# A change to a kernel

A Trainium2 kernel in raw Bass. Each change is traced through the code before it is run; then its result is given, and at the end why.

## The inputs

From the reference program:

~~~python
kernel_name = 'mk_perceiver_d2_seqx_r4_2e2080'
~~~

The reference program's inputs, by name, type and shape:

~~~text
x: float32 [1, 256, 512]
ctx_2048: float32 [1, 4096, 512]
L0_xattn_Wq: float32 [512, 512]
L0_xattn_Wk: float32 [512, 512]
L0_xattn_Wv: float32 [512, 512]
L0_attn_Wq: float32 [512, 512]
L0_attn_bq: float32 [512]
L0_attn_Bq: float32 [16, 512]
L0_attn_Aq: float32 [512, 16]
L0_attn_Wk: float32 [512, 512]
L0_attn_bk: float32 [512]
L0_attn_Bk: float32 [16, 512]
L0_attn_Ak: float32 [512, 16]
L0_attn_Wv: float32 [512, 512]
L0_attn_bv: float32 [512]
L0_attn_Bv: float32 [16, 512]
L0_attn_Av: float32 [512, 16]
L0_attn_Wo: float32 [512, 512]
L0_attn_bo: float32 [512]
L0_attn_Bo: float32 [16, 512]
L0_attn_Ao: float32 [512, 16]
L0_ffn_gate_w: float32 [16, 512]
L0_ffn_w_gate: float32 [16, 512, 352]
L0_ffn_w_up: float32 [16, 512, 352]
L0_ffn_w_down: float32 [16, 352, 512]
L0_ffn_ws_gate: float32 [512, 704]
L0_ffn_ws_up: float32 [512, 704]
L0_ffn_ws_down: float32 [704, 512]
L1_xattn_wq: float32 [512, 512]
L1_xattn_bq: float32 [512]
L1_xattn_wkv: float32 [1024, 512]
L1_xattn_bkv: float32 [1024]
L1_xattn_wp: float32 [512, 512]
L1_xattn_bp: float32 [512]
L1_attn_wq: float32 [512, 512]
L1_attn_wk: float32 [512, 128]
L1_attn_wv: float32 [512, 128]
L1_attn_wo: float32 [512, 512]
L1_ffn_wg: float32 [32, 512]
L1_ffn_w1: float32 [32, 512, 192]
L1_ffn_v1: float32 [32, 512, 192]
L1_ffn_w2: float32 [32, 192, 512]
~~~

## The kernel

This version passes the check below. Parts that the changes do not touch are left out, as marked.

~~~python
from contextlib import ExitStack
import concourse.bass as bass
import numpy as np
from concourse import mybir
F32 = mybir.dt.float32
F32R = mybir.dt.float32r
F16 = mybir.dt.float16
BF16 = mybir.dt.bfloat16
ALU = mybir.AluOpType
ACT = mybir.ActivationFunctionType
AX = mybir.AxisListType.X
P = 128
D = 512
NC = D // P
L = 256
# ... lines 16 to 22 left out
def stage_setup(nc, ctx, A):
# ... lines 24 to 33 left out
    g.step, g.var_ready, g.rstd_ready, g.normed, g.turned = (
        ctx.enter_context(nc.semaphore("norm_" + n)) for n in ("step", "var_ready", "rstd_ready", "normed", "turned"))
    loaded = ctx.enter_context(nc.semaphore("x_loaded"))
    cleared = ctx.enter_context(nc.semaphore("ident_cleared"))
    made = ctx.enter_context(nc.semaphore("ident_made"))
    with nc.semaphore("first_of_stages") as first:
        g.stage_semaphores = range(first.num, 256)
    with nc.Block() as block:
        @block.sync
        def _(sp):
            sp.dma_start(g.x[:, :, :], A["x"]).then_inc(loaded, 16)
            sp.wait_ge(loaded, 16)
# ... lines 46 to 56 left out
def stage_layernorm(nc, g, tag):
    with ExitStack() as ctx:
# ... lines 59 to 64 left out
        with nc.Block() as block:
# ... lines 66 to 98 left out
            def _(act):
                act.wait_ge(g.turned, 2 * i + 2)
                act.activation(g.xnT[:, 2:4, :].rearrange("p c n -> p (c n)"), g.bank[1][:, :], ACT.Copy)
# ... lines 102 to 113 left out
def stage_cross0_queries(nc, g, A, q_pad):
    with ExitStack() as ctx:
        def sb(name, shape, dt):
            return ctx.enter_context(nc.sbuf_tensor("q0_" + name, shape, dt))
        def sem(name):
            return ctx.enter_context(nc.semaphore("q0_" + name))
# ... lines 120 to 126 left out
        w_loaded, projected, squared, summed, powered, step, stacked, turned, qstep, pad_cleared = (
            sem(n) for n in ("w_loaded", "projected", "squared", "summed", "powered", "step", "stacked",
                             "turned", "qstep", "pad_cleared"))
        with nc.Block() as block:
            @block.sync
            def _(sp):
                sp.dma_start(w[:, :, :], A["x0_wqT"]).then_inc(w_loaded, 16)
# ... lines 134 to 142 left out
            def _(pe):
                pe.wait_ge(w_loaded, 16)
# ... lines 145 to 159 left out
            def _(act):
# ... lines 161 to 164 left out
                for b in range(4):
                    act.wait_ge(turned, b + 1)
                    v = g.bank[2 + b][:, :].bitcast(F16).rearrange("p (a n) -> p a n", a=4)
                    act.activation(q_pad[0:64, 4 * b:4 * b + 4, 0:L], v[0:64], ACT.Copy)
# ... lines 169 to 201 left out
def split_weights(nc, g, tag, src, raw, hi, lo, n):
    with ExitStack() as ctx:
        loaded = [ctx.enter_context(nc.semaphore(f"{tag}loaded{u}")) for u in range(2)]
        rounded = ctx.enter_context(nc.semaphore(tag + "rounded"))
        split = ctx.enter_context(nc.semaphore(tag + "split"))
        with nc.Block() as block:
            @block.sync
            def _(sp):
                for i in range(n):
                    if i >= 2:
                        sp.wait_ge(split, i - 1)
                    sp.dma_start(raw[:, i % 2, :], src[:, i, :]).then_inc(loaded[i % 2], 16)
            @block.scalar
            def _(act):
                for i in range(n):
                    act.wait_ge(loaded[i % 2], 16 * (i // 2 + 1))
                    act.activation(hi[:, i, :], raw[:, i % 2, :], ACT.Copy).then_inc(rounded, 1)
# ... lines 219 to 228 left out
def stage_cross0(nc, g, A):
    with ExitStack() as ctx:
        def sb(name, shape, dt):
            return ctx.enter_context(nc.sbuf_tensor("x0_" + name, shape, dt))
        def sem(name):
            return ctx.enter_context(nc.semaphore("x0_" + name))
# ... lines 235 to 275 left out
        with nc.Block() as block:
# ... lines 277 to 285 left out
            def _(pool):
# ... lines 287 to 292 left out
                turns(pool, lambda T, u, prep, split: rms(T + 1) if prep else None)
            @block.tensor
            def _(pe):
# ... lines 296 to 333 left out
                def body(T, u, prep, split):
                    for j in range(XP):
# ... lines 336 to 343 left out
                        if prep and j in K_AT:
                            project(T + 1, 1 - u, K_AT.index(j), 0)
                        if prep and j in V_AT:
# ... lines 347 to 349 left out
                    if prep:
# ... lines 351 to 353 left out
                    if prep:
# ... lines 355 to 357 left out
            def _(act):
# ... lines 359 to 361 left out
                def take_values(n, s):
                    act.wait_ge(v_projected, n + 1)
                    act.activation(vals[:, s, :, 0:XHD], v_bank[:, :].rearrange("p (h d) -> p h d", d=XHD),
                                   ACT.Copy).then_inc(vals_ready, 1)
                def take_keys(n, s):
                    act.wait_ge(turned_b, n + 1)
                    act.activation(keysT[:, s, XP // 2:XP, :].rearrange("p a n -> p (a n)"),
                                   v_bank[:, :].bitcast(F16), ACT.Copy).then_inc(keys_b_ready, 1)
                act.sem_inc(probs_ready, SCORE_BANKS)
# ... lines 371 to 373 left out
                def body(T, u, prep, split):
                    for j in range(XP):
# ... lines 376 to 379 left out
                        if prep and j == 4:
                            act.wait_ge(k_summed, T + 1)
                            square(T + 1)
                    if prep:
# ... lines 384 to 387 left out
            def _(dve):
# ... lines 389 to 419 left out
                dve.sem_inc(pv_done, PROB_SLOTS)
# ... lines 421 to 424 left out
                def body(T, u, prep, split):
# ... lines 426 to 428 left out
                    if prep:
# ... lines 430 to 433 left out
        with nc.Block() as block:
            @block.scalar
            def _(act):
                for b in range(4):
                    act.activation(oT[:, 2 * b:2 * b + 2, :].rearrange("p a n -> p (a n)"), g.bank[b][:, :],
                                   ACT.Copy).then_inc(oT_ready, 1)
# ... lines 440 to 465 left out
def attention_core(nc, g, tag, pairs, scale, q_of, k_of, pv_of, mask, outT):
    LAG, S_BANKS, SLOTS = 3, 4, 4
    items = pairs * NT
    with ExitStack() as ctx:
        def sb(name, shape, dt):
            return ctx.enter_context(nc.sbuf_tensor(tag + name, shape, dt))
        def sem(name):
            return ctx.enter_context(nc.semaphore(tag + name))
# ... lines 474 to 484 left out
        with nc.Block() as block:
# ... lines 486 to 546 left out
            def _(act):
# ... lines 548 to 556 left out
                def take(i):
# ... lines 558 to 561 left out
                    act.activation(probsT[:, p % 2, :, :, t * P:(t + 1) * P],
                                   g.bank[4 + t][:, :].rearrange("p (k a n) -> p k a n", k=NT, a=2),
                                   ACT.Copy).then_inc(probsT_ready, 1)
# ... lines 565 to 570 left out
                act.activation(outT[:, 2:4, :].rearrange("p c n -> p (c n)"), g.bank[7][:, :], ACT.Copy)
A_H, A_HD, RANK, LORA = 16, 32, 16, 0.5
def stage_attn0(nc, g, A):
    with ExitStack() as ctx:
        def sb(name, shape, dt):
            return ctx.enter_context(nc.sbuf_tensor("a0_" + name, shape, dt))
        def sem(name):
            return ctx.enter_context(nc.semaphore("a0_" + name))
# ... lines 579 to 587 left out
        w_loaded = [sem("w_loaded_" + n) for n in names]
# ... lines 589 to 591 left out
        with nc.Block() as block:
            @block.sync
            def _(sp):
                sp.dma_start(down[:, :, :, :], A["a0_down"]).then_inc(down_loaded, 16)
                sp.dma_start(up[:, :, :], A["a0_up"]).then_inc(up_loaded, 16)
                for n in range(4):
                    sp.dma_start(w[n][:, :, :], A["a0_w" + names[n] + "T"]).then_inc(w_loaded[n], 16)
# ... lines 599 to 603 left out
            def _(pe):
# ... lines 605 to 612 left out
                for n in range(2):
                    pe.wait_ge(w_loaded[n], 16)
# ... lines 615 to 620 left out
                pe.wait_ge(w_loaded[2], 16)
# ... lines 622 to 643 left out
            def _(act):
                act.wait_ge(q_done, 1)
                for b in range(2):
                    act.activation(qT[:, 2 * b:2 * b + 2, :].rearrange("p c n -> p (c n)"), g.bank[4 + b][:, :],
                                   ACT.Copy)
                act.wait_ge(v_done, 1)
                for t in range(NT):
                    act.activation(v[:, t, :], g.bank[t][:, :], ACT.Copy)
# ... lines 652 to 662 left out
        with nc.Block() as block:
            @block.tensor
            def _(pe):
# ... lines 666 to 669 left out
                pe.wait_ge(w_loaded[3], 16)
# ... lines 671 to 686 left out
def stage_attn1(nc, g, A):
    with ExitStack() as ctx:
        def sb(name, shape, dt):
            return ctx.enter_context(nc.sbuf_tensor("a1_" + name, shape, dt))
        def sem(name):
            return ctx.enter_context(nc.semaphore("a1_" + name))
# ... lines 693 to 705 left out
        with nc.Block() as block:
# ... lines 707 to 721 left out
            def _(pe):
                for n, (w, loaded, done) in enumerate(((wq, wq_loaded, q_done), (wk, wk_loaded, k_done))):
                    pe.wait_ge(loaded, 16)
# ... lines 725 to 745 left out
            def _(act):
                act.wait_ge(q_done, 1)
                for b in range(2):
                    act.activation(qT[:, 2 * b:2 * b + 2, :].rearrange("p c n -> p (c n)"), g.bank[4 + b][:, :],
                                   ACT.Copy, scale=B_HD ** -0.5)
                act.wait_ge(v_cleared, 1)
                act.wait_ge(v_done, 1)
                for t in range(NT):
                    act.activation(v[:, t, :, 1, :], g.bank[t][:, 0:P].rearrange("p (h d) -> p h d", d=B_HD),
                                   ACT.Copy)
# ... lines 756 to 789 left out
    after(dve.tensor_reduce(grid, src, AX, ALU.max, apply_absolute_value=True))
# ... lines 791 to 796 left out
def stage_cross1(nc, g, A):
    with ExitStack() as ctx:
        def sb(name, shape, dt, c=ctx):
            return c.enter_context(nc.sbuf_tensor("x1_" + name, shape, dt))
        def sem(name):
            return ctx.enter_context(nc.semaphore("x1_" + name))
# ... lines 803 to 809 left out
        with ExitStack() as c1:
# ... lines 811 to 822 left out
            with nc.Block() as block:
# ... lines 824 to 833 left out
                def _(dve):
# ... lines 835 to 840 left out
                    dve.sem_inc(x_rounded, 1)
                    dve.wait_ge(wq_loaded, 16)
                    for m in range(NC):
                        n = rounded(wq[:, m, :], 2 + m)
                        dve.sem_inc(wq_rounded, 1)
# ... lines 846 to 862 left out
                    for m in range(NC):
                        n = rounded(wp[:, m, :], 6 + m)
                        dve.sem_inc(wp_rounded, 1)
# ... lines 866 to 892 left out
                def _(act):
                    for b in range(2):
                        act.wait_ge(x_turned, b + 1)
                        act.activation(xqT[:, 2 * b:2 * b + 2, :].rearrange("p c n -> p (c n)"), g.bank[b][:, :],
                                       ACT.Copy).then_inc(x_copied, 1)
                    for i, dst in enumerate((wqT, wpT)):
                        for c in range(NC):
                            act.wait_ge(w_turned, NC * i + c + 1)
                            act.activation(dst[:, c, :], g.bank[4 + c][:, :], ACT.Copy).then_inc(w_copied, 1)
        with ExitStack() as c2:
# ... lines 903 to 923 left out
            with nc.Block() as block:
# ... lines 925 to 943 left out
                def _(pe):
# ... lines 945 to 967 left out
                    def body(k, u, prep, more):
                        pe.wait_ge(keys_hi_ready, 2 * k + 2)
                        for i in range(2 * UNITS * STEPS):
# ... lines 971 to 974 left out
                            if prep:
# ... lines 976 to 979 left out
                def _(act):
                    act.sem_inc(unit_taken, UNITS)
                    def take(n, s, u, w, stored):
# ... lines 983 to 990 left out
                        else:
                            act.activation(vals[:, bass.ds(2 * n + w - 2, 1), :].rearrange("p a n -> p (a n)"),
                                           g.bank[4 + w][:, :], ACT.Copy).then_inc(unit_taken, 1)
                        if w == 2:
                            act.wait_ge(unit_taken, UNITS * n + UNITS + 2)
                            act.activation(keys_hi[:, u, :, s * 2 * P:(s + 1) * 2 * P], keys[:, s, :, :],
                                           ACT.Copy).then_inc(keys_hi_ready, 1)
                    def body(k, u, prep, more):
                        if prep:
# ... lines 1000 to 1008 left out
                def _(dve):
                    def split(n, s, loaded):
                        dve.wait_ge(ctx_loaded[s], loaded)
# ... lines 1012 to 1015 left out
                    def body(k, u, prep, more):
                        for i in range(32):
                            if prep and i == 1:
                                dve.wait_ge(unit_done, UNITS * (2 * k + 2))
                                split(2 * k + 3, 1, 16 * (k + 2))
                            if more and i == 18:
# ... lines 1022 to 1026 left out
                    dve.sem_inc(scores_read, BANKS)
# ... lines 1028 to 1034 left out
        with ExitStack() as c3:
            peak = sb("peak", [P, NT, Y_H], F32, c3)
            diag = sb("diag", [P, Y_H, NT, P], F32R, c3)
            with nc.Block() as block:
# ... lines 1039 to 1055 left out
                def _(act):
                    for p in range(Y_PAIRS):
                        act.wait_ge(spread_done, p + 1)
                        act.activation(shift[:, 2 * p:2 * p + 2, :].rearrange("p a n -> p (a n)"),
                                       g.bank[p][:, :], ACT.Copy)
        with ExitStack() as c4:
# ... lines 1062 to 1079 left out
            with nc.Block() as block:
# ... lines 1081 to 1091 left out
                def _(pool):
# ... lines 1093 to 1097 left out
                    def body(T, u, first, prep):
                        if prep:
# ... lines 1100 to 1103 left out
                def _(dve):
                    def split(T, u, loaded):
                        dve.wait_ge(k_loaded[u], loaded)
# ... lines 1107 to 1110 left out
                    def body(T, u, first, prep):
                        for p in range(Y_PAIRS):
# ... lines 1113 to 1118 left out
                            if prep and p == 1:
                                split(T + 1, 1 - u, 16 if first else 8 * (T + 1 - (1 - u)) + 16)
                    dve.sem_inc(s_shifted, 4)
# ... lines 1122 to 1124 left out
                def _(act):
                    def body(T, u, first, prep):
# ... lines 1127 to 1132 left out
                    act.sem_inc(probs_ready, RING)
                    turns(act, body)
                @block.tensor
                def _(pe):
# ... lines 1137 to 1150 left out
                    def body(T, u, first, prep):
# ... lines 1152 to 1165 left out
                    pe.sem_inc(pv_done, RING)
# ... lines 1167 to 1173 left out
        with ExitStack() as c5:
# ... lines 1175 to 1187 left out
            with nc.Block() as block:
# ... lines 1189 to 1193 left out
                def _(act):
                    for dst, b in ((oT, 4), (sT, 6)):
                        for i in range(2):
                            act.activation(dst[:, 2 * i:2 * i + 2, :].rearrange("p a n -> p (a n)"),
                                           g.bank[b + i][:, :], ACT.Copy).then_inc(acc_taken, 1)
                    for b in range(2):
                        act.wait_ge(o_turned, b + 1)
                        act.activation(oqT[:, 2 * b:2 * b + 2, :].rearrange("p c n -> p (c n)"), g.bank[4 + b][:, :],
                                       ACT.Copy).then_inc(o_taken, 1)
# ... lines 1203 to 1227 left out
                def _(dve):
# ... lines 1229 to 1244 left out
                    for t in range(NT):
# ... lines 1246 to 1248 left out
                        dve.sem_inc(rounded, 1)
                    for t in range(NT):
                        dve.wait_ge(projected, t + 1)
                        dve.tensor_tensor(g.x[:, t, :], g.x[:, t, :], g.bank[6 + t][:, :], ALU.add)
def stage_moe(nc, g, A, tag, experts, best, hidden, shared, normalise):
    total = experts + shared
    widths = [min(P, hidden - f) for f in range(0, hidden, P)]
    FC = len(widths)
    FULL = sum(w == P for w in widths)
    PAD = 8 - best
    with ExitStack() as ctx:
        def sb(name, shape, dt, c=ctx):
            return c.enter_context(nc.sbuf_tensor(tag + name, shape, dt))
        def sem(name):
            return ctx.enter_context(nc.semaphore(tag + name))
        x_hi = sb("x_hi", [P, NC, L], F32R)
        x_lo = sb("x_lo", [P, NC, L], F32R)
        route = sb("route", [P, NT, total], F32)
        gu_raw = sb("gu_raw", [P, 2, NC, 2 * hidden], F32)
        gu_hi = sb("gu_hi", [P, 2, NC, 2 * hidden], F32R)
        gu_lo = sb("gu_lo", [P, 2, NC, 2 * hidden], F32R)
        dn_raw = sb("dn_raw", [P, 2, FC, D], F32)
        dn_hi = sb("dn_hi", [P, 2, FC, D], F32R)
        dn_lo = sb("dn_lo", [P, 2, FC, D], F32R)
        with ExitStack() as c1:
            gate = sb("gate", [P, NC, experts], F32, c1)
            scores = sb("scores", [P, NT, experts + PAD], F32, c1)
            marked = sb("marked", [P, NT, experts + PAD], F32, c1)
            top = sb("top", [P, NT, 8], F32, c1)
            stat = sb("stat", [P, NT, 4], F32, c1)
            gate_loaded, logits_ready, shift_ready, exps_ready, step, x_rounded = (sem(n) for n in (
                "gate_loaded", "logits_ready", "shift_ready", "exps_ready", "step", "x_rounded"))
            with nc.Block() as block:
                @block.sync
                def _(sp):
                    sp.dma_start(gate[:, :, :], A[tag + "gate"]).then_inc(gate_loaded, 16)
                @block.tensor
                def _(pe):
                    pe.wait_ge(gate_loaded, 16)
                    for t in range(NT):
                        for c in range(NC):
                            last = pe.matmul(g.bank[t][:, 0:experts], g.xnT[:, c, t * P:(t + 1) * P],
                                             gate[:, c, :], start=(c == 0), stop=(c == NC - 1))
                    last.then_inc(logits_ready, 1)
                @block.scalar
                def _(act):
                    act.activation(x_hi[:, :, :], g.xnT[:, :, :], ACT.Copy).then_inc(x_rounded, 1)
                    act.wait_ge(shift_ready, 1)
                    for t in range(NT):
                        act.activation(scores[:, t, 0:experts], g.bank[t][:, 0:experts], ACT.Exp,
                                       bias=stat[:, t, 0:1], accum_out=stat[:, t, 1:2]).then_inc(exps_ready, 1)
                @block.vector
                def _(dve):
                    n = 0
                    def after(ins):
                        nonlocal n
                        ins.then_inc(step, 1)
                        n += 1
                        dve.wait_ge(step, n)
                    if shared:
                        dve.memset(route[:, :, experts:total], 1.0)
                    if PAD:
                        dve.memset(scores[:, :, experts:experts + PAD], 2.0)
                    dve.wait_ge(logits_ready, 1)
                    for t in range(NT):
                        after(dve.tensor_reduce(top[:, t, 0:1], g.bank[t][:, 0:experts], AX, ALU.max))
                    last = dve.tensor_scalar(stat[:, :, 0:1], top[:, :, 0:1], -1.0, None, ALU.mult)
                    last.then_inc(shift_ready, 1)
                    dve.wait_ge(exps_ready, NT)
                    after(dve.reciprocal(stat[:, :, 2:3], stat[:, :, 1:2]))
                    for t in range(NT):
                        s = scores[:, t, 0:experts]
                        after(dve.tensor_scalar(s, s, stat[:, t, 2:3], None, ALU.mult))
                        after(dve.max(top[:, t, :], scores[:, t, :]))
                        after(dve.match_replace(marked[:, t, :], top[:, t, :], scores[:, t, :], -1.0))
                        after(dve.scalar_tensor_tensor(out=route[:, t, 0:experts], in0=marked[:, t, 0:experts],
                                                       scalar=0.0, in1=s, op0=ALU.is_lt, op1=ALU.mult))
                        if normalise:
                            r = route[:, t, 0:experts]
                            after(dve.tensor_reduce(stat[:, t, 3:4], r, AX, ALU.add))
                            after(dve.reciprocal(stat[:, t, 3:4], stat[:, t, 3:4]))
# ... lines 1330 to 1337 stand in the diff
        gu_rounded, w_rounded, gu_split, w_split, gu_done, silu_ready, h_ready, h_rounded, h_split, y_done, y_added = (
            sem(n) for n in ("gu_rounded", "w_rounded", "gu_split", "w_split", "gu_done", "silu_ready", "h_ready",
                             "h_rounded", "h_split", "y_done", "y_added"))
        LOADS = 3 if FULL < FC else 2
        gu_bank, y_bank = g.bank[0:FC], g.bank[4:8]
        def turns(eng, body):
            with eng.Fori(0, total // 2 - 1) as i:
                body(2 * i, 0, True, True)
                body(2 * i + 1, 1, True, True)
            body(total - 2, 0, True, False)
            body(total - 1, 1, False, False)
        with nc.Block() as block:
            @block.sync
            def _(sp):
                def load(e, u):
                    sp.dma_start(gu_raw[:, u, :, :], A[tag + "gu"][e]).then_inc(w_loaded[u], 16)
                    d = A[tag + "down"][e]
                    sp.dma_start(dn_raw[:, u, 0:FULL, :],
                                 d[0:FULL * P].rearrange("(f p) n -> p f n", p=P)).then_inc(w_loaded[u], 16)
                    if FULL < FC:
                        sp.dma_start(dn_raw[0:widths[-1], u, FULL, :], d[FULL * P:hidden]).then_inc(w_loaded[u], 16)
                load(0, 0)
                load(1, 1)
                with sp.Fori(0, total // 2 - 1) as i:
                    for u in range(2):
                        sp.wait_ge(w_split, 2 * i + u + 1)
                        load(2 * i + u + 2, u)
            def down_parts(b, u):
                yield b[:, u, 0:FULL, :]
                if FULL < FC:
# ... lines 1368 to 1396 stand in the diff
                def split_up(e, u, c):
                    dve.wait_ge(gu_rounded, NC * e + c + 1)
                    dve.tensor_tensor(gu_lo[:, u, c, :], gu_raw[:, u, c, :], gu_hi[:, u, c, :].bitcast(F32),
                                      ALU.subtract).then_inc(gu_split, 1)
                def split_down(e, u):
                    dve.wait_ge(w_rounded, e + 1)
                    for lo, raw, hi in zip(down_parts(dn_lo, u), down_parts(dn_raw, u), down_parts(dn_hi, u)):
                        last = dve.tensor_tensor(lo, raw, hi.bitcast(F32), ALU.subtract)
                    last.then_inc(w_split, 1)
# ... lines 1406 to 1424 stand in the diff
                        split_up(e, e, c)
                    split_down(e, e)
                    if e == 0:
# ... lines 1428 to 1442 stand in the diff
            def _(pe):
                def up(e, u):
                    for f, w in enumerate(widths):
# ... lines 1446 to 1452 stand in the diff
                            for c in range(NC):
                                last = product3(pe, o, [b[:, u, c, at:at + w] for b in (gu_hi, gu_lo)],
                                                [b[:, c, :] for b in (x_hi, x_lo)], c == 0, c == NC - 1)
                        last.then_inc(gu_done, 1)
                def down(e, u):
                    pe.wait_ge(w_split, e + 1)
                    pe.wait_ge(h_split, FC * e + FC)
                    for t in range(NT):
                        pe.wait_ge(y_added, 2 * e + t + 1)
                        for f, w in enumerate(widths):
                            last = product3(pe, y_bank[2 * u + t][:, :],
                                            [b[0:w, u, f, t * P:(t + 1) * P] for b in (h_hi, h_lo)],
                                            [b[0:w, u, f, :] for b in (dn_hi, dn_lo)], f == 0, f == FC - 1)
                        last.then_inc(y_done, 1)
                up(0, 0)
                def body(e, u, prep, more):
                    if prep:
                        up(e + 1, 1 - u)
                    down(e, u)
                turns(pe, body)
def stage_moe0(nc, g, A):
    stage_moe(nc, g, A, "m0_", 16, 2, 352, 2, False)
def stage_moe1(nc, g, A):
    stage_moe(nc, g, A, "m1_", 32, 8, 192, 0, True)
STAGES = {"x0": stage_cross0, "a0": stage_attn0, "m0": stage_moe0,
          "x1": stage_cross1, "a1": stage_attn1, "m1": stage_moe1}
def perceiver(nc, A, out, stages=tuple(STAGES)):
    with ExitStack() as ctx:
        g = stage_setup(nc, ctx, A)
        for name in stages:
            stage_layernorm(nc, g, "ln_" + name + "_")
            STAGES[name](nc, g, A)
        stage_finish(nc, ctx, g, out)
def chunked(w):
    return np.ascontiguousarray(w.reshape(-1, P, w.shape[-1]).transpose(1, 0, 2))
def lay_out(inputs):
    a = {k: np.asarray(v) for k, v in inputs.items()}
    ctx_rows = a["ctx_2048"][0]
    out = {
        "x": np.ascontiguousarray(a["x"][0].reshape(NT, P, D).transpose(1, 0, 2)),
        "ctxT": np.ascontiguousarray(ctx_rows.reshape(MT, P, NC, P).transpose(0, 3, 2, 1).reshape(MT, P, D)),
        "x0_wqT": chunked(a["L0_xattn_Wq"].T),
    }
    kv = np.concatenate([a["L0_xattn_Wk"], a["L0_xattn_Wv"]], axis=0)
    out["x0_wkvT"] = chunked(np.concatenate([kv[0::2], kv[1::2]], axis=0).T)
    out["a0_down"] = np.ascontiguousarray(np.stack([chunked(a[f"L0_attn_B{n}"].T) for n in "qkvo"], axis=2))
    out["a0_up"] = np.ascontiguousarray(np.stack(
        [np.concatenate([a[f"L0_attn_A{n}"].T, a[f"L0_attn_b{n}"][None]], axis=0) for n in "qkvo"], axis=1))
    for n in "qkvo":
        out[f"a0_w{n}T"] = chunked(a[f"L0_attn_W{n}"].T)
    out["a1_wq"] = chunked(a["L1_attn_wq"])
    wk = a["L1_attn_wk"].reshape(D, B_KV, 1, B_HD)
    out["a1_wk"] = chunked(np.broadcast_to(wk, (D, B_KV, B_H // B_KV, B_HD)).reshape(D, D))
    out["a1_wv"] = chunked(a["L1_attn_wv"])
    out["a1_wo"] = chunked(a["L1_attn_wo"])
    out["rows16"] = np.ascontiguousarray(np.repeat(np.eye(8, dtype=np.float32), B_HD, axis=0))
    out["ctxT2"] = np.ascontiguousarray(ctx_rows.reshape(MT // 2, 2 * P, NC, P).transpose(0, 3, 2, 1))
    out["x1_wq"] = chunked(a["L1_xattn_wq"])
    out["x1_wp"] = chunked(a["L1_xattn_wp"])
    out["x1_wkvT"] = chunked(a["L1_xattn_wkv"].T)
    out["x1_bias"] = np.ascontiguousarray(
        np.stack([a["L1_xattn_bq"], a["L1_xattn_bkv"][:D]]).reshape(2, NC, P).transpose(2, 0, 1))
    out["x1_bv"] = np.ascontiguousarray(np.broadcast_to(a["L1_xattn_bkv"][None, D:], (P, D)))
    out["x1_bp"] = np.ascontiguousarray(a["L1_xattn_bp"][None])
    def experts(tag, gate, wg, wu, wd):
        out[tag + "gate"] = chunked(gate.T)
        gu = np.concatenate([wg, wu], axis=2)
        out[tag + "gu"] = np.ascontiguousarray(gu.reshape(gu.shape[0], NC, P, -1).transpose(0, 2, 1, 3))
        out[tag + "down"] = np.ascontiguousarray(wd)
    def halves(w, axis):
        return np.stack(np.split(w, 2, axis=axis))
    experts("m0_", a["L0_ffn_gate_w"],
            np.concatenate([a["L0_ffn_w_gate"], halves(a["L0_ffn_ws_gate"], 1)]),
            np.concatenate([a["L0_ffn_w_up"], halves(a["L0_ffn_ws_up"], 1)]),
            np.concatenate([a["L0_ffn_w_down"], halves(a["L0_ffn_ws_down"], 0)]))
    experts("m1_", a["L1_ffn_wg"], a["L1_ffn_w1"], a["L1_ffn_v1"], a["L1_ffn_w2"])
    return out
def kernel(**inputs):
    import concourse.bacc as bacc
    from concourse.bass_utils import run_bass_kernel_spmd
# ... lines 1533 to 1540 left out
~~~

## The check

Each version is built for the chip and then run in the instruction-level simulator with its race detector on. The run must end, and the outputs must be finite and agree with the reference within bounds. A version can fail by a data race, a semaphore race, a deadlock, NaN or inf, wrong values, a read of memory that it has not written, or a refusal by the build. The simulator fills memory that was never written with NaN and refuses most reads of bytes that still belong to an earlier tile. The race detector takes semaphore waits and drains, with what follows from them, as order. Queue order serves between TensorE's matmuls and transposes, except in the row-tile case below; on another engine it does not order a compute instruction's write after an earlier compute instruction's read, whatever the distance. It also counts as data races, when nothing orders them, two engines on one PSUM bank and 32-partition quadrant, reads included; two matmuls from different row tiles of one tiling mode into one bank and quadrant; and two Pool instructions in which different Q7 cores both read or both write the same 16 partitions, the cores being counted from each operand's start partition. A wait on an engine's compute instruction covers its earlier compute instructions. Most reads of SBUF or PSUM bytes last written under another tensor's name are refused, padding included.

## Change 1, to the kernel above

~~~diff
--- before.py
+++ after.py
@@ -1330,8 +1330,8 @@
                             after(dve.tensor_scalar(r, r, stat[:, t, 3:4], None, ALU.mult))
                     dve.wait_ge(x_rounded, 1)
                     dve.tensor_tensor(x_lo[:, :, :], g.xnT[:, :, :], x_hi[:, :, :].bitcast(F32), ALU.subtract)
-        silu = sb("silu", [P, 2, L], F32)
-        h = sb("h", [P, 2, L], F32)
+        silu = sb("silu", [P, FC, L], F32)
+        h = sb("h", [P, FC, L], F32)
         h_hi = sb("h_hi", [P, 2, FC, L], F32R)
         h_lo = sb("h_lo", [P, 2, FC, L], F32R)
         w_loaded = [sem("w_loaded0"), sem("w_loaded1")]
@@ -1368,29 +1368,38 @@
                     yield b[0:widths[-1], u, FULL, :]
             @block.scalar
             def _(act):
-                def round_weights(e, u, loaded):
-                    act.wait_ge(w_loaded[u], loaded)
-                    for c in range(NC):
-                        act.activation(gu_hi[:, u, c, :], gu_raw[:, u, c, :], ACT.Copy).then_inc(gu_rounded, 1)
+                def round_up(u, c):
+                    act.activation(gu_hi[:, u, c, :], gu_raw[:, u, c, :], ACT.Copy).then_inc(gu_rounded, 1)
+                def round_down(u):
                     for dst, src in zip(down_parts(dn_hi, u), down_parts(dn_raw, u)):
                         last = act.activation(dst, src, ACT.Copy)
                     last.then_inc(w_rounded, 1)
                 def activate(e, f):
                     act.wait_ge(gu_done, FC * e + f + 1)
                     act.wait_ge(h_ready, FC * e + f + 1)
-                    act.activation(silu[0:widths[f], f % 2, :], gu_bank[f][0:widths[f], 0:L],
+                    act.activation(silu[0:widths[f], f, :], gu_bank[f][0:widths[f], 0:L],
                                    ACT.Silu).then_inc(silu_ready, 1)
-                round_weights(0, 0, 16 * LOADS)
-                round_weights(1, 1, 16 * LOADS)
+                for e in range(2):
+                    act.wait_ge(w_loaded[e], 16 * LOADS)
+                    for c in range(NC):
+                        round_up(e, c)
+                    round_down(e)
                 for f in range(FC):
                     activate(0, f)
                 def body(e, u, prep, more):
-                    if prep:
-                        for f in range(FC):
+                    if more:
+                        act.wait_ge(w_loaded[u], 8 * LOADS * (e - u) + 32 * LOADS)
+                        act.wait_ge(gu_done, FC * e + FC)
+                        for c in range(2):
+                            round_up(u, c)
+                    for f in range(FC):
+                        if prep:
                             activate(e + 1, f)
+                        if more and f < 2:
+                            round_up(u, 2 + f)
                     if more:
                         act.wait_ge(y_done, 2 * e + 2)
-                        round_weights(e + 2, u, 8 * LOADS * (e - u) + 32 * LOADS)
+                        round_down(u)
                 turns(act, body)
             @block.vector
             def _(dve):
@@ -1406,19 +1415,19 @@
                 def hide(e, u, f):
                     w = widths[f]
                     dve.wait_ge(silu_ready, FC * e + f + 1)
-                    dve.tensor_tensor(h[0:w, f % 2, :], silu[0:w, f % 2, :], gu_bank[f][0:w, L:2 * L],
+                    dve.tensor_tensor(h[0:w, f, :], silu[0:w, f, :], gu_bank[f][0:w, L:2 * L],
                                       ALU.mult).then_inc(h_ready, 1)
-                    dve.wait_ge(h_ready, FC * e + f + 1 + 2)
-                    dve.tensor_copy(h_hi[0:w, u, f, :], h[0:w, f % 2, :]).then_inc(h_rounded, 1)
+                    dve.wait_ge(h_ready, FC * e + f + 1 + FC)
+                    dve.tensor_copy(h_hi[0:w, u, f, :], h[0:w, f, :]).then_inc(h_rounded, 1)
                     dve.wait_ge(h_rounded, FC * e + f + 1)
-                    dve.tensor_tensor(h_lo[0:w, u, f, :], h[0:w, f % 2, :], h_hi[0:w, u, f, :].bitcast(F32),
+                    dve.tensor_tensor(h_lo[0:w, u, f, :], h[0:w, f, :], h_hi[0:w, u, f, :].bitcast(F32),
                                       ALU.subtract).then_inc(h_split, 1)
                 def add(e, u, t):
                     dve.wait_ge(y_done, 2 * e + t + 1)
                     dve.scalar_tensor_tensor(out=g.x[:, t, :], in0=y_bank[2 * u + t][:, :],
                                              scalar=route[:, t, bass.ds(e, 1)], in1=g.x[:, t, :], op0=ALU.mult,
                                              op1=ALU.add).then_inc(y_added, 1)
-                dve.sem_inc(h_ready, 2)
+                dve.sem_inc(h_ready, FC)
                 dve.sem_inc(y_added, 4)
                 for e in range(2):
                     for c in range(NC):
@@ -1428,15 +1437,18 @@
                         for f in range(FC):
                             hide(0, 0, f)
                 def body(e, u, prep, more):
-                    if prep:
-                        for f in range(FC):
+                    if more:
+                        for c in range(2):
+                            split_up(e + 2, u, c)
+                    for f in range(FC):
+                        if prep:
                             hide(e + 1, 1 - u, f)
+                        if more and f < 2:
+                            split_up(e + 2, u, 2 + f)
                     for t in range(NT):
                         dve.wait_ge(y_added, 2 * e + t + 3)
                         add(e, u, t)
                     if more:
-                        for c in range(NC):
-                            split_up(e + 2, u, c)
                         split_down(e + 2, u)
                 turns(dve, body)
             @block.tensor
@@ -1446,7 +1458,7 @@
                         if f == 0:
                             pe.wait_ge(gu_split, NC * e + NC)
                         if not (isinstance(e, int) and e == 0):
-                            pe.wait_ge(h_ready, FC * (e - 1) + f + 3)
+                            pe.wait_ge(h_ready, FC * e + f + 1)
                         for half in range(2):
                             o = gu_bank[f][0:w, half * L:(half + 1) * L]
                             at = half * hidden + f * P
~~~

### Trace

1. Hunks in order.
 - `silu` and `h` grow from `[P, 2, L]` to `[P, FC, L]`.
 - ACT: `round_weights` is divided into `round_up(u, c)` and `round_down(u)`. `silu` is indexed by `f`. In `body`, the `w_loaded` wait and a new `gu_done` wait come first, up-rounding is interleaved with `activate`, and `round_down` stays after `y_done`.
 - DVE: `hide` uses slot `f`, and the `h_ready` bias goes from 2 to FC. `split_up(e + 2, …)` moves ahead of and between the hides. `split_down` stays last.
 - PE: the `h_ready` wait in `up` becomes `FC * e + f + 1`.

2. Shapes. For m0, hidden is 352, so widths are 128, 128, 96. FC=3, FULL=2, LOADS=3, total=18. For m1, hidden is 192, so widths are 128, 64. FC=2, FULL=1, LOADS=3, total=32. Growth is 1 KiB per tensor in m0 and none in m1. The stage's second-phase tensors in m0 sum to 8192+144+67584+36864+6144+12288 = 131216 bytes per partition. That leaves over 75 KiB under the usable 208 KiB, against which 2 KiB is small. The globals are partly unseen.

3. Does the `h_ready` arithmetic hold at every user? `dve.sem_inc(h_ready, FC)` gives 3, and the product of `hide(e, f)` brings it to FC+FC*e+f+1. DVE's own wait is `FC * e + f + 1 + FC`, exactly its own product. PE's `up(e, f)` waits for FC*e+f+1, which is the product of `hide(e-1, f)`. For m0, `up(1, 0)` waits for 4 = 3 + first hide. The old form waited for 3 = 2+1, the same event. ACT's `activate(e, f)` waits for FC*e+f+1, again `hide(e-1, f)`, the last reader of `silu` slot `f`. At e=0 the waits 1, 2, 3 are all met by the bias. At m0's last expert, e=17, f=2, the wait is 54 = 3+48+3, `hide(16, 2)`. In m1 with FC=2, e=1, f=1, it is 4 = 2+2, `hide(0, 1)`. The counts agree.

4. Can PE overwrite `gu_bank[f]` under a reader? `hide(e-1, f)` reads the upper half and starts only after `silu_ready`, so the ACT read of the lower half is finished as well. The increment sits on the multiply itself. The ACT/DVE pair on one bank is ordered by `dve.wait_ge(silu_ready, FC * e + f + 1)`. No bank collision.

5. Does DVE overwrite `h[f]` while its earlier subtract still reads it? Queue order does not serve here. After the subtract of `hide(e, 0)` comes the product of `hide(e, 1)` and its own `h_ready` wait, which covers the earlier subtract. The subtract of the last `f` is followed by the product of `hide(e+1, 0)` and its wait, before `hide(e+1, FC-1)` writes that slot. With FC at least 2 in both stages, every reuse has such a wait in between. Read after write inside `hide` has the `h_ready` and `h_rounded` waits.

6. Is `h_hi[:, 1-u, f]` free when `hide(e+1, 1-u, f)` writes it? Its reader is `down(e-1, 1-u)`. DVE ran `add(e-1, 1-u, 1)` in the previous body, and that waited for `y_done` at 2(e-1)+2. Closed; `h_lo` likewise.

7. The early rounding: does `round_up(u, c)` for expert e+2 overwrite `gu_hi` that PE or DVE still reads? ACT waits `gu_done, FC * e + FC`, the last matmul of `up(e)`, so all of PE's reads of `gu_hi[u]` are done. DVE's reads in `split_up(e)` precede, since `up(e)` waited for `gu_split` at NC*e+NC. For e=0 that is `gu_done` 3 and `gu_split` 4.

8. Is the data there? The `w_loaded[u]` target is 8*LOADS*(e-u)+32*LOADS. For m0 e=0 it is 96 = two sets of 3×16; at e=2 it is 144, three sets; at e=15, u=1 it is 336+96 = 432, nine sets of 48, for expert 17 as slot 1's ninth. This covers `dn_raw` too, so the later `round_down` needs no second wait. No increment of a further set can come early: load e+4 waits for `w_split` e+3, which follows both roundings of e+2.

9. Is `gu_lo[u]` free for the moved `split_up(e + 2, u, c)`? It waits `gu_rounded` at NC*(e+2)+c+1. ACT issued that rounding after `gu_done` for `up(e)`, so PE's reads of `gu_lo[u]` are finished. Rounding order: eight in the preamble, then 9, 10, 11, 12 in body 0. DVE at e=0 waits for 9, 10, then 11, 12. The chunk indices match: 0, 1 first, 2 after f=0, 3 after f=1. With FC=2 both interleaved chunks still happen.

10. Down side: `dn_hi[u]` is rewritten after `y_done` 2e+2, with `down(e)` finished. `dn_lo[u]` is rewritten after `add(e)` waited on the same. The DMA over `gu_raw[u]` and `dn_raw[u]` waits for `w_split` e+1. The last down subtract follows the four up subtracts on DVE and the `w_rounded` wait, whose ACT instruction follows the four up copies. That order survives the split.

11. Could the new order deadlock? ACT body e first needs load e+2, hence `w_split` e+1. For e=0 that is the preamble's `split_down(0)`. For e=1 it is `split_down(1)`, which needs only preamble rounding and `hide(0)`, whose activations precede. For e=2 it is `split_down(2)`, the end of DVE body 0. That needs `w_rounded` 3 from the end of ACT body 0 and `y_done` 2 from `down(0)`. All are earlier than ACT body 2. The `gu_done` wait is already met, since `activate(e, FC-1)` waited for the same value.

12. DVE body e now stands at `split_up(e+2)` before the hides. ACT supplies chunks 0 and 1 before its first `activate(e+1)`. PE's `up(e+1)` needs `split_up(e+1)` and `hide(e, f)`, both from DVE body e-1. PE before that needs `down(e-1)`: `w_split` e, `h_split` FC*e and adds of e-3, all already issued. Then `activate(e+1, 0)`, `round_up` 2, `activate(e+1, 1)`, `round_up` 3 feed DVE in the same order it waits. No cycle. In the tail, body total-2 has `more` false: only activations, hides, adds. Body total-1 does only the adds, and ACT does nothing.

13. Can the early `gu_split` increments confuse PE? PE's wait in `up(e+1)` is NC*(e+1)+NC, met by `split_up(e+1, 3)`. Larger values come later from the same in-order engine and cannot meet it first. `gu_rounded` is likewise ACT only, and `h_ready` DVE only.

14. Values and operands: the same copies, subtractions and products are performed, in the same dtypes. Slot 2 of `silu` and `h` is written and read on partitions 0:96 only, so no unwritten bytes are read. `h` and `silu` start on partition 0, so the quadrant rule for two SBUF inputs is kept.

15. Weighing: no fault is found. The riskiest new access is ACT's early write of `gu_hi[:, u, c, :]` for expert e+2, closed by `act.wait_ge(gu_done, FC * e + FC)`, with `gu_lo` closed through `gu_rounded`. The forecast is that the version passes.

Verdict before the run: it passes the check (chance of passing: 93 in 100).

### Result

The version passed the check.

## Why change 1 passed

A near version failed with a data race:

~~~text
RaceCondition: Single-core race (core 0)
WRITE(m0_silu) without proper synchronization with prior op READ(m0_silu) which is DVE instruction #515, but this WRITE is only synchronized with DVE instructions through #514.
Prior Instruction I-2489 : DVE TensorTensor wait:S[m0_silu_ready]>=R[DVE_tmp_2464] out=[dt.float32@m0_h_set:[[512, 96], [1, 256]]] in=[dt.float32@m0_silu_set:[[512, 96], [1, 256]], dt.float32@bank2_set+256:[[512, 96], [1, 256]]] op=AluOpType.mult  update:S[m0_h_ready]++1
[cut]
~~~

From that version to this one:

~~~diff
--- before.py
+++ after.py
@@ -1331,6 +1331,6 @@
                     dve.wait_ge(x_rounded, 1)
                     dve.tensor_tensor(x_lo[:, :, :], g.xnT[:, :, :], x_hi[:, :, :].bitcast(F32), ALU.subtract)
-        silu = sb("silu", [P, 2, L], F32)
-        h = sb("h", [P, 2, L], F32)
+        silu = sb("silu", [P, FC, L], F32)
+        h = sb("h", [P, FC, L], F32)
         h_hi = sb("h_hi", [P, 2, FC, L], F32R)
         h_lo = sb("h_lo", [P, 2, FC, L], F32R)
@@ -1378,5 +1378,5 @@
                     act.wait_ge(gu_done, FC * e + f + 1)
                     act.wait_ge(h_ready, FC * e + f + 1)
-                    act.activation(silu[0:widths[f], f % 2, :], gu_bank[f][0:widths[f], 0:L],
+                    act.activation(silu[0:widths[f], f, :], gu_bank[f][0:widths[f], 0:L],
                                    ACT.Silu).then_inc(silu_ready, 1)
                 for e in range(2):
@@ -1416,10 +1416,10 @@
                     w = widths[f]
                     dve.wait_ge(silu_ready, FC * e + f + 1)
-                    dve.tensor_tensor(h[0:w, f % 2, :], silu[0:w, f % 2, :], gu_bank[f][0:w, L:2 * L],
+                    dve.tensor_tensor(h[0:w, f, :], silu[0:w, f, :], gu_bank[f][0:w, L:2 * L],
                                       ALU.mult).then_inc(h_ready, 1)
-                    dve.wait_ge(h_ready, FC * e + f + 1 + 2)
-                    dve.tensor_copy(h_hi[0:w, u, f, :], h[0:w, f % 2, :]).then_inc(h_rounded, 1)
+                    dve.wait_ge(h_ready, FC * e + f + 1 + FC)
+                    dve.tensor_copy(h_hi[0:w, u, f, :], h[0:w, f, :]).then_inc(h_rounded, 1)
                     dve.wait_ge(h_rounded, FC * e + f + 1)
-                    dve.tensor_tensor(h_lo[0:w, u, f, :], h[0:w, f % 2, :], h_hi[0:w, u, f, :].bitcast(F32),
+                    dve.tensor_tensor(h_lo[0:w, u, f, :], h[0:w, f, :], h_hi[0:w, u, f, :].bitcast(F32),
                                       ALU.subtract).then_inc(h_split, 1)
                 def add(e, u, t):
@@ -1428,5 +1428,5 @@
                                              scalar=route[:, t, bass.ds(e, 1)], in1=g.x[:, t, :], op0=ALU.mult,
                                              op1=ALU.add).then_inc(y_added, 1)
-                dve.sem_inc(h_ready, 2)
+                dve.sem_inc(h_ready, FC)
                 dve.sem_inc(y_added, 4)
                 for e in range(2):
@@ -1459,5 +1459,5 @@
                             pe.wait_ge(gu_split, NC * e + NC)
                         if not (isinstance(e, int) and e == 0):
-                            pe.wait_ge(h_ready, FC * (e - 1) + f + 3)
+                            pe.wait_ge(h_ready, FC * e + f + 1)
                         for half in range(2):
                             o = gu_bank[f][0:w, half * L:(half + 1) * L]
~~~

The easiest place to break was reuse of a `silu` slot, because chunk 3 of `split_up(e + 2, u, 2 + f)` now precedes `hide(e + 1, 1 - u, 2)` in m0. Before the change, all four `split_up` calls followed every hide. PE's `pe.wait_ge(gu_split, NC * e + NC)`, and through it `gu_done`, therefore carried the last hide to ACT.

The near version lost that cover while keeping `f % 2` and a bias of 2. With FC=3, chunk f=2 and the next expert's f=0 share slot 0. ACT's wait `FC * e + f + 1` then stood for FC*e+f-1 products, one short of the previous reader. PE's old wait, with `+ 3`, covered only `hide(e-1, 0)` at f=0.

The message shows this reader: 96 partitions, slot 0 and `bank2_set+256` are f=2, with #515 unordered and only #514 covered. The writer is likely `activate(e+1, 0)`, first for expert 2, as `split_up(1, …)` still follows `hide(0, …)` in the preamble.

Here slots are indexed by `f` and the bias is FC. ACT's same wait now means that the product of `hide(e-1, f)`, the slot's last reader, is complete. The counts come from the code. The required order is the stated race rule, confirmed by the message.

On a chip. No chip run of this version is shown, and a pass in the simulator leaves that open.

The trace in hindsight. The forecast was right. Step 3 decided it: with bias FC, the wait FC*e+f+1 is the product of `hide(e-1, f)`, for example 54 = 3+48+3 for expert 17, f=2, and 4 = 2+2 in m1. Step 5 closes reuse of `h`, and steps 7 and 9 close the early writes of `gu_hi` and `gu_lo`. The trace does not say that moving `split_up` removed the cover that `gu_split` gave the last hide, but its direct count makes that cover unnecessary. The result settles the ordering, deadlock and space doubts for the check; the global tensors' space in step 2 rested partly on left-out lines.

To carry over. When work is moved ahead of the last reader of a ring buffer, check which old semaphore chain carried that reader, and count the slot's own wait where the chunk count (3) is no multiple of the slot count (2).
